# Group-normalised single-head self-attention with output projection and residual, four images

A Trainium2 kernel in raw Bass, and a series of changes to it. Each change is traced through the code, then its result is given.

The kernel processes four images of 128 channels by 1024 positions. For each it applies a four-group normalisation, projects queries, keys and folded value-output weights, computes softmax attention in eight blocks of 128 queries, and adds the bias and the input. The tensor engine does the statistics sums, projections, scores, transposes and mixing in PSUM. ScalarE takes exponentials and the rounded heads of split operands, VectorE takes maxima, tails and results, Pool builds constants and scales probabilities, and the sync queue loads and stores. `y` is one SBUF buffer rewritten for every image, `probs` is a ring of four blocks, and `projected` and `mixed` are single PSUM banks that first also hold the normalisation sums. Each compute engine runs a prologue, a `Fori` loop of three trips and an epilogue, and counting semaphores order all accesses between engines.

## The reference

~~~python
import numpy as np
import jax
import jax.numpy as jnp
def _softmax(x, axis=-1):
    return jax.nn.softmax(x, axis=axis)
def _gelu(x):
    return jax.nn.gelu(x, approximate=True)
def _silu(x):
    return jax.nn.silu(x)
def _sigmoid(x):
    return jax.nn.sigmoid(x)
def _layernorm(x, axis=-1, eps=1e-05):
    m = jnp.mean(x, axis=axis, keepdims=True)
    v = jnp.var(x, axis=axis, keepdims=True)
    return (x - m) / jnp.sqrt(v + eps)
def _scatter_add(tgt, idx, src, axis=0):
    return tgt.at[idx].add(src)
def _segment_sum(src, seg, n):
    return jax.ops.segment_sum(src, seg, n)
kernel_name = 'mk_conv_seq_d1_conv_nchw256_r2_398f8d'
def setup_inputs(seed: int=0):
    np.random.seed(seed)
    _w = jnp.asarray
    def _rec_inputs():
        import jax
        import jax.numpy as jnp
        _gk = jax.random.key(seed)
        x = -0.0002928 + 1 * jax.random.normal(jax.random.fold_in(_gk, 1), (4, 128, 32, 32), jnp.float32)
        return x
    x = _rec_inputs()
    def _L0_conv_setup():
        import jax, jax.numpy as jnp
        import numpy as np
        EPS = 1e-05
        N_GROUPS = 4
        key = jax.random.key(seed)
        ks = jax.random.split(key, 4)
        B, C, H, W = (4, 128, 32, 32)
        x = jax.random.normal(ks[0], (B, C, H, W), dtype=jnp.float32)
        gn_gamma = jnp.ones((C,), dtype=jnp.float32)
        gn_beta = jnp.zeros((C,), dtype=jnp.float32)
        w_qkv = jax.random.normal(ks[1], (3 * C, C), dtype=jnp.float32) / np.sqrt(C)
        b_qkv = jnp.zeros((3 * C,), dtype=jnp.float32)
        w_out = jax.random.normal(ks[2], (C, C), dtype=jnp.float32) / np.sqrt(C)
        b_out = jnp.zeros((C,), dtype=jnp.float32)
        return {'x': x, 'gn_gamma': gn_gamma, 'gn_beta': gn_beta, 'w_qkv': w_qkv, 'b_qkv': b_qkv, 'w_out': w_out, 'b_out': b_out}
    _L0_conv_all = _L0_conv_setup()
    _L0_conv_in = {k: v for k, v in _L0_conv_all.items() if k in ('gn_gamma', 'gn_beta', 'w_qkv', 'b_qkv', 'w_out', 'b_out')}
    del _L0_conv_all
    return {'x': x, 'L0_conv_gn_gamma': _L0_conv_in['gn_gamma'], 'L0_conv_gn_beta': _L0_conv_in['gn_beta'], 'L0_conv_w_qkv': _L0_conv_in['w_qkv'], 'L0_conv_b_qkv': _L0_conv_in['b_qkv'], 'L0_conv_w_out': _L0_conv_in['w_out'], 'L0_conv_b_out': _L0_conv_in['b_out']}
def reference(x, L0_conv_gn_gamma, L0_conv_gn_beta, L0_conv_w_qkv, L0_conv_b_qkv, L0_conv_w_out, L0_conv_b_out):
    import jax
    import jax.numpy as jnp
    def _L0_conv_ref(x, gn_gamma, gn_beta, w_qkv, b_qkv, w_out, b_out):
        import jax, jax.numpy as jnp
        import numpy as np
        EPS = 1e-05
        N_GROUPS = 4
        B, C, H, W = x.shape
        N = H * W
        xg = x.reshape(B, N_GROUPS, C // N_GROUPS, H, W)
        mu = xg.mean(axis=(2, 3, 4), keepdims=True)
        var = xg.var(axis=(2, 3, 4), keepdims=True)
        y = ((xg - mu) * jax.lax.rsqrt(var + EPS)).reshape(B, C, H, W)
        y = y * gn_gamma[None, :, None, None] + gn_beta[None, :, None, None]
        qkv = jnp.einsum('bchw,dc->bdhw', y, w_qkv) + b_qkv[None, :, None, None]
        q, k, v = jnp.split(qkv, 3, axis=1)
        q = q.reshape(B, C, N).transpose(0, 2, 1)
        k = k.reshape(B, C, N)
        v = v.reshape(B, C, N).transpose(0, 2, 1)
        scores = jnp.einsum('bnc,bcm->bnm', q, k) * C ** (-0.5)
        w = jax.nn.softmax(scores, axis=-1)
        a = jnp.einsum('bnm,bmc->bnc', w, v)
        a = a.transpose(0, 2, 1).reshape(B, C, H, W)
        out = jnp.einsum('bchw,dc->bdhw', a, w_out) + b_out[None, :, None, None]
        return x + out
    def _gn(v, G=32, eps=1e-05):
        B_, C_, H_, W_ = v.shape
        g = v.reshape(B_, G, C_ // G, H_, W_)
        m = jnp.mean(g, axis=(2, 3, 4), keepdims=True)
        s = jnp.var(g, axis=(2, 3, 4), keepdims=True)
        return ((g - m) / jnp.sqrt(s + eps)).reshape(v.shape)
    def _ln_c(v, eps=1e-06):
        m = jnp.mean(v, axis=1, keepdims=True)
        s = jnp.var(v, axis=1, keepdims=True)
        return (v - m) / jnp.sqrt(s + eps)
    def _ln_t(v, eps=1e-05):
        m = jnp.mean(v, axis=-1, keepdims=True)
        s = jnp.var(v, axis=-1, keepdims=True)
        return (v - m) / jnp.sqrt(s + eps)
    def _to_tokens(v):
        B_, C_, H_, W_ = v.shape
        return v.reshape(B_, C_, H_ * W_).transpose(0, 2, 1)
    def _from_tokens(t, like):
        B_, C_, H_, W_ = like.shape
        return t.transpose(0, 2, 1).reshape(B_, C_, H_, W_)
    x = _L0_conv_ref(x, L0_conv_gn_gamma, L0_conv_gn_beta, L0_conv_w_qkv, L0_conv_b_qkv, L0_conv_w_out, L0_conv_b_out)
    return x
_drawn_inputs = setup_inputs
def setup_inputs(seed=0):
    import zlib
    import numpy as np
    out = dict(_drawn_inputs(seed))
    spreads = {'L0_conv_gn_gamma': (1.0, 0.2),
     'L0_conv_gn_beta': (0.0, 0.1),
     'L0_conv_b_qkv': (0.0, 0.1),
     'L0_conv_b_out': (0.0, 0.1)}
    factors = {}
    for name, (base, spread) in spreads.items():
        noise = np.random.default_rng([zlib.crc32(name.encode()), seed]).standard_normal(out[name].shape)
        drawn = base * np.exp(spread * noise) if base else spread * noise
        out[name] = jnp.asarray(drawn.astype(out[name].dtype))
    for name, factor in factors.items():
        out[name] = (out[name] * factor).astype(out[name].dtype)
    return out
~~~

## The kernel

This version passes the check below.

~~~python
import concourse.bass as bass
from concourse import mybir
from contextlib import ExitStack
def attention_kernel(nc, x, vectors, weights, out):
    fp32 = mybir.dt.float32
    fp32r = mybir.dt.float32r
    ALU = mybir.AluOpType
    ACT = mybir.ActivationFunctionType
    AX = mybir.AxisListType
    BATCHES, C, H, W = x.shape
    N = H * W
    GROUPS = 4
    CG = C // GROUPS
    EPS = 1e-5
    SCALE = float(C) ** -0.5
    HALF = 512
    HALVES = N // HALF
    BLOCKS = N // 128
    QB = HALF // 128
    KB = HALF // 128
    PAIR = BLOCKS // QB
    PJ = 6
    K0, Q0, K1, Q1, VA, VB = range(PJ)
    RING = 4
    x_v = x.rearrange("b c h w -> b c (h w)")
    out_v = out.rearrange("b c h w -> b c (h w)")
    ctx = ExitStack()
    with ctx:
        def sb(name, shape, dt=fp32):
            return ctx.enter_context(nc.sbuf_tensor(name, shape, dt))
        def ps(name, shape):
            return ctx.enter_context(nc.psum_tensor(name, shape, fp32))
        def sem(name):
            return ctx.enter_context(nc.semaphore(name))
        xs = sb("xs", [C, BATCHES * N])
        vecs = sb("vecs", [C, 6])
        GAMMA, BETA, BQ, BK, BV, BOUT = (vecs[:, i:i + 1] for i in range(6))
        ws = sb("ws", [128, 4, C])
        WQ_T, WK_T, WV, WOUT_T = (ws[:, i, :] for i in range(4))
        ident = sb("ident", [128, 128])
        group_mean = sb("group_mean", [128, 128])
        minus_mean = sb("minus_mean", [128, 128])
        minus_half = sb("minus_half", [128, BATCHES])
        centring = sb("centring", [128, 128])
        wq_hi, wq_lo = sb("wq_hi", [C, C], fp32r), sb("wq_lo", [C, C], fp32r)
        wk_hi, wk_lo = sb("wk_hi", [C, C], fp32r), sb("wk_lo", [C, C], fp32r)
        wv_out = sb("wv_out", [C, C])
        bq_scaled = sb("bq_scaled", [C, 1])
        out_bias = sb("out_bias", [C, 1])
        stats = sb("stats", [C, BATCHES * HALVES, 6])
        mean_var = sb("mean_var", [C, BATCHES, 2])
        spread = sb("spread", [C, BATCHES])
        var_eps = sb("var_eps", [C, BATCHES])
        rstd = sb("rstd", [C, BATCHES])
        norm_a = sb("norm_a", [C, BATCHES])
        norm_b = sb("norm_b", [C, BATCHES])
        y = sb("y", [C, N])
        y_hi, y_lo = sb("y_hi", [C, N], fp32r), sb("y_lo", [C, N], fp32r)
        y_keys = sb("y_keys", [C, N])
        q_hi, q_lo = sb("q_hi", [C, N], fp32r), sb("q_lo", [C, N], fp32r)
        k_hi, k_lo = sb("k_hi", [C, 2 * N], fp32r), sb("k_lo", [C, 2 * N], fp32r)
        v_hi, v_lo = sb("v_hi", [128, N], fp32r), sb("v_lo", [128, N], fp32r)
        neg_max = sb("neg_max", [128, BLOCKS])
        row_sum = sb("row_sum", [128, BLOCKS])
        inv_sum = sb("inv_sum", [128, BLOCKS])
        probs = sb("probs", [128, RING, N])
        pt_hi = sb("pt_hi", [128, 2, BLOCKS, HALF], fp32r)
        pt_lo = sb("pt_lo", [128, 2, BLOCKS, HALF], fp32r)
        result = sb("result", [C, 2, HALF])
        scores = ps("scores", [128, 2, N])
        turned = ps("turned", [128, 2, HALF])
        mixed = ps("mixed", [C, HALF])
        projected = ps("projected", [128, HALF])
        FIRST_BANK = (projected, mixed, turned[:, 0, :], turned[:, 1, :])
        DEV, VARIANCE = 0, 8
        s_x = [sem(f"x_loaded{b}") for b in range(BATCHES)]
        s_x_half = sem("second_half_of_first_x_loaded")
        s_w = sem("weights_loaded")
        s_vecs = sem("vectors_loaded")
        s_const = sem("constants_made")
        s_step = sem("dve_step")
        s_means = sem("channel_means_ready")
        s_gmean = sem("group_means_ready")
        s_spread = sem("channel_spreads_ready")
        s_gvar = sem("group_variances_ready")
        s_var_eps = sem("variance_eps_ready")
        s_rstd = sem("rstd_ready")
        s_norm = sem("norm_ready")
        s_w_hi = sem("weight_heads_ready")
        s_w_lo = sem("weight_tails_ready")
        s_wv = sem("folded_weights_ready")
        s_wv_out = sem("folded_weights_taken")
        s_y = sem("y_ready")
        s_y_0a = sem("first_y_left_half_ready")
        s_y_0b = sem("first_y_right_half_ready")
        s_y_hi_0 = sem("first_y_head_half_ready")
        s_y_lo_0a = sem("first_y_tail_left_half_ready")
        s_y_lo_0b = sem("first_y_tail_right_half_ready")
        s_y_hi = sem("y_head_ready")
        s_y_lo = sem("y_tail_ready")
        s_y_keys = sem("y_keys_ready")
        s_pj = sem("projected_ready")
        s_pj_hi = sem("projection_head_ready")
        s_pj_lo = sem("projection_tail_ready")
        s_scores = sem("scores_ready")
        s_max = sem("max_ready")
        s_exp = sem("exp_ready")
        s_inv = sem("inv_sum_ready")
        s_probs = sem("probs_normalised")
        s_turned = sem("probs_turned")
        s_pt_hi = sem("turned_head_ready")
        s_pt_lo = sem("turned_tail_ready")
        s_mixed = sem("mixed_chunk_done")
        s_result = sem("result_ready")
        s_stored = [sem("stored_even"), sem("stored_odd")]
        s_pool = sem("pool_go")
        block_ctx = ctx.enter_context(nc.Block())
        def wait(eng, s, value):
            if isinstance(value, int) and value <= 0:
                return
            eng.wait_ge(s, value)
        @block_ctx.sync
        def _(sp):
            sp.dma_start(xs[:, 0:HALF], x_v[0, :, 0:HALF]).then_inc(s_x[0], 16)
            sp.dma_start(ws[:, :, :], weights.rearrange("p (t c) -> p t c", t=4)).then_inc(s_w, 16)
            for b in range(1, BATCHES):
                sp.dma_start(xs[:, b * N:(b + 1) * N], x_v[b]).then_inc(s_x[b], 16)
            def store(b, g):
                sp.wait_ge(s_result, PAIR_GROUPS * b + g + 1)
                sp.dma_start(out_v[b, :, g * HALF:(g + 1) * HALF] if isinstance(b, int) else
                             out_v[bass.ds(b, 1), :, g * HALF:(g + 1) * HALF].rearrange("b c n -> (b c) n"),
                             result[:, g, :]).then_inc(s_stored[g], 16)
            with sp.Fori(0, BATCHES) as b:
                for g in range(PAIR_GROUPS):
                    store(b, g)
            for g in range(PAIR_GROUPS):
                sp.wait_ge(s_stored[g], 16 * BATCHES)
        @block_ctx.gpsimd
        def _(pool):
            pool.memset(ident[:, :], 0.0).then_inc(s_const, 1)
            pool.memset(group_mean[:, :], 0.0).then_inc(s_const, 1)
            pool.memset(minus_half[:, :], -0.5).then_inc(s_const, 1)
            pool.wait_ge(s_const, 3)
            pool.affine_select(out=ident[:, :], in_=ident[:, :], compare_op=ALU.not_equal, fill=1.0,
                               base=0, pattern=[[-1, 128]], channel_multiplier=1).then_inc(s_const, 1)
            for g in range(GROUPS):
                pool.wait_ge(s_const, 4 + g)
                pool.memset(group_mean[g * CG:(g + 1) * CG, g * CG:(g + 1) * CG], 1.0 / CG).then_inc(s_const, 1)
            pool.wait_ge(s_const, 4 + GROUPS)
            pool.tensor_tensor(centring[:, :], ident[:, :], group_mean[:, :], ALU.subtract).then_inc(s_const, 1)
            pool.tensor_scalar(minus_mean[:, :], group_mean[:, :], -1.0, None, ALU.mult).then_inc(s_const, 1)
            def rstd_of(lo, hi, n):
                pool.wait_ge(s_var_eps, n)
                pool.tensor_tensor(rstd[:, lo:hi], var_eps[:, lo:hi], minus_half[:, lo:hi],
                                   ALU.pow).then_inc(s_rstd, 1)
            def normalised_second():
                pool.wait_ge(s_norm, 2)
                pool.wait_ge(s_y_lo_0a, 1)
                pool.wait_ge(s_y_lo_0b, 1)
                pool.wait_ge(s_y_keys, 1)
                pool.tensor_scalar(y[:, :], xs[:, N:2 * N], norm_a[:, 1:2], norm_b[:, 1:2],
                                   ALU.mult, ALU.add).then_inc(s_y, 1)
            def y_tail(c):
                pool.wait_ge(s_y, c)
                pool.wait_ge(s_y_hi, c)
                pool.tensor_tensor(y_lo[:, :], y[:, :], y_hi[:, :].bitcast(fp32),
                                   ALU.subtract).then_inc(s_y_lo, 1)
            def normalise(b, i):
                pool.wait_ge(s_inv, BLOCKS * b + i + 1)
                pool.sem_inc(s_pool, 1)
                pool.tensor_scalar(probs[:, i % RING, :], probs[:, i % RING, :], inv_sum[:, i:i + 1], 1.0,
                                   ALU.mult, ALU.mult).then_inc(s_probs, 1)
            rstd_of(0, 1, 1)
            right = slice(HALF, N)
            pool.wait_ge(s_norm, 1)
            pool.tensor_scalar(y[:, right], xs[:, right], norm_a[:, 0:1], norm_b[:, 0:1],
                               ALU.mult, ALU.add).then_inc(s_y_0b, 1)
            pool.wait_ge(s_y_0b, 1)
            pool.wait_ge(s_y_hi_0, 2)
            pool.tensor_tensor(y_lo[:, right], y[:, right], y_hi[:, right].bitcast(fp32),
                               ALU.subtract).then_inc(s_y_lo_0b, 1)
            normalise(0, 0)
            normalise(0, 1)
            def steps(b, lo, hi, last=False, first=False):
                for i in range(lo, hi):
                    if i + 2 < BLOCKS:
                        normalise(b, i + 2)
                    elif not last:
                        normalise(b + 1, i + 2 - BLOCKS)
                    if first and i == 0:
                        rstd_of(1, BATCHES, 2)
                    if first and i == 2:
                        normalised_second()
                    if i == 3:
                        y_tail(b + 1)
            steps(0, 0, QB, first=True)
            with pool.Fori(0, BATCHES - 1) as b:
                steps(b, QB, BLOCKS)
                steps(b + 1, 0, QB)
            steps(BATCHES - 1, QB, BLOCKS, last=True)
        @block_ctx.scalar
        def _(act):
            act.dma_start(xs[:, HALF:N], x_v[0, :, HALF:N]).then_inc(s_x_half, 16)
            act.dma_start(vecs[:, :], vectors).then_inc(s_vecs, 16)
            def y_head(c):
                act.wait_ge(s_y, c)
                act.wait_ge(s_pj, PJ * c - PJ + Q1 + 1)
                act.activation(y_hi[:, :], y[:, :], ACT.Copy).then_inc(s_y_hi, 1)
            def keep_y(c):
                if isinstance(c, int):
                    act.wait_ge(s_y_0a, 1)
                    act.wait_ge(s_y_0b, 1)
                else:
                    act.wait_ge(s_y, c)
                if not isinstance(c, int) or c >= 1:
                    act.wait_ge(s_pj, PJ * c)
                act.activation(y_keys[:, :], y[:, :], ACT.Copy).then_inc(s_y_keys, 1)
            def projection_head(c, p, bank=projected):
                act.wait_ge(s_pj, PJ * c + p + 1)
                bank = bank[:, 0:HALF]
                if p in (K0, K1):
                    half = bass.ds(c % 2 * N + (p - K0) // 2 * HALF, HALF)
                    act.activation(k_hi[:, half], bank, ACT.Identity, bias=BK).then_inc(s_pj_hi, 1)
                elif p in (Q0, Q1):
                    half = bass.ds((p - Q0) // 2 * HALF, HALF)
                    act.activation(q_hi[:, half], bank, ACT.Identity,
                                   bias=bq_scaled[:, :]).then_inc(s_pj_hi, 1)
                else:
                    half = bass.ds((p - VA) * HALF, HALF)
                    act.activation(v_hi[:, half], bank, ACT.Copy).then_inc(s_pj_hi, 1)
            def exponentials(b, i):
                act.wait_ge(s_max, BLOCKS * b + i + 1)
                wait(act, s_turned, 2 * (BLOCKS * b + i - RING + 1))
                act.activation(probs[:, i % RING, :], scores[:, i % 2, :], ACT.Exp,
                               bias=neg_max[:, i:i + 1], accum_out=row_sum[:, i:i + 1]).then_inc(s_exp, 1)
            def turned_heads(b, i):
                g = i // QB
                if i % QB == 0:
                    wait(act, s_mixed, QB * (PAIR_GROUPS * b + g - 1))
                for j in range(2):
                    act.wait_ge(s_turned, 2 * (BLOCKS * b + i) + j + 1)
                    act.activation(pt_hi[:, g, j * KB:(j + 1) * KB, i % QB * 128:(i % QB + 1) * 128],
                                   turned[:, j, :].rearrange("p (k n) -> p k n", k=KB),
                                   ACT.Copy).then_inc(s_pt_hi, 1)
            act.wait_ge(s_w, 16)
            act.activation(wq_hi[:, :], WQ_T, ACT.Copy, scale=SCALE).then_inc(s_w_hi, 1)
            act.activation(wk_hi[:, :], WK_T, ACT.Copy).then_inc(s_w_hi, 1)
            act.wait_ge(s_norm, 1)
            for h in range(HALVES):
                half = slice(h * HALF, (h + 1) * HALF)
                act.activation(y_hi[:, half], xs[:, half], ACT.Identity, scale=norm_a[:, 0:1],
                               bias=norm_b[:, 0:1]).then_inc(s_y_hi_0, 1)
            act.wait_ge(s_w_lo, 3)
            for p in (K0, Q0, K1, Q1):
                projection_head(0, p, FIRST_BANK[p])
            exponentials(0, 0)
            exponentials(0, 1)
            keep_y(0)
            def steps(b, lo, hi, last=False, first=False):
                for i in range(lo, hi):
                    if i == 4:
                        projection_head(b, VB)
                    if i in (5, 6) and not last:
                        projection_head(b + 1, {5: Q0, 6: K1}[i])
                    if i == 3:
                        y_head(b + 1)
                    turned_heads(b, i)
                    if i == 2:
                        projection_head(b, VA)
                    if i in (4, 7) and not last:
                        projection_head(b + 1, {4: K0, 7: Q1}[i])
                    if i + 2 < BLOCKS:
                        exponentials(b, i + 2)
                    elif not last:
                        exponentials(b + 1, i + 2 - BLOCKS)
                    if i == 4 and not last:
                        keep_y(b + 1)
            steps(0, 0, QB)
            with act.Fori(0, BATCHES - 1) as b:
                steps(b, QB, BLOCKS)
                steps(b + 1, 0, QB)
            steps(BATCHES - 1, QB, BLOCKS, last=True)
        @block_ctx.vector
        def _(dve):
            steps_done = [0]
            def step(ins):
                steps_done[0] += 1
                ins.then_inc(s_step, 1)
            def own_steps():
                dve.wait_ge(s_step, steps_done[0])
            def half_stats(b, h):
                if b > 0:
                    dve.wait_ge(s_x[b], 16)
                else:
                    dve.wait_ge((s_x[0], s_x_half)[h], 16)
                step(dve.bn_stats(stats[:, b * HALVES + h, :],
                                  xs[:, b * N + h * HALF:b * N + (h + 1) * HALF]))
            def channel_stats(lo, hi):
                own_steps()
                for b in range(lo, hi):
                    mm = dve.bn_aggr(mean_var[:, b, :], stats[:, b * HALVES:(b + 1) * HALVES, :]
                                     .rearrange("p a k -> p (a k)"))
                    mm.then_inc(s_means, 1)
            def channel_spreads(lo, hi, n, sums):
                dve.wait_ge(s_gmean, n)
                for b in range(lo, hi):
                    deviation = sums[:, DEV + b:DEV + b + 1]
                    mm = dve.scalar_tensor_tensor(out=spread[:, b:b + 1], in0=deviation, scalar=deviation,
                                                  in1=mean_var[:, b, 1:2], op0=ALU.mult, op1=ALU.add)
                    mm.then_inc(s_spread, 1)
            def variances(lo, hi, n, sums):
                dve.wait_ge(s_gvar, n)
                dve.tensor_scalar(var_eps[:, lo:hi], sums[:, VARIANCE + lo:VARIANCE + hi], EPS, None,
                                  ALU.add).then_inc(s_var_eps, 1)
            def coefficients(lo, hi, n, minus_means):
                dve.wait_ge(s_rstd, n)
                step(dve.tensor_scalar(norm_a[:, lo:hi], rstd[:, lo:hi], GAMMA, None, ALU.mult))
                own_steps()
                for b in range(lo, hi):
                    mm = dve.scalar_tensor_tensor(out=norm_b[:, b:b + 1], in0=minus_means[:, b:b + 1], scalar=norm_a[:, b:b + 1],
                                                  in1=BETA, op0=ALU.mult, op1=ALU.add)
                    if b == hi - 1:
                        mm.then_inc(s_norm, 1)
                    else:
                        step(mm)
            def normalised(c, source):
                dve.wait_ge(s_y_lo, c - 1)
                dve.wait_ge(s_y_keys, c)
                dve.tensor_scalar(y[:, :], xs[:, bass.ds(source * N, N)], norm_a[:, bass.ds(source, 1)],
                                  norm_b[:, bass.ds(source, 1)], ALU.mult, ALU.add).then_inc(s_y, 1)
            def projection_tail(c, p, bank=projected):
                dve.wait_ge(s_pj_hi, PJ * c + p + 1)
                bank = bank[:, 0:HALF]
                if p in (K0, K1):
                    half = bass.ds(c % 2 * N + (p - K0) // 2 * HALF, HALF)
                    dve.scalar_tensor_tensor(out=k_lo[:, half], in0=bank, scalar=BK,
                                             in1=k_hi[:, half].bitcast(fp32), op0=ALU.add,
                                             op1=ALU.subtract).then_inc(s_pj_lo, 1)
                elif p in (Q0, Q1):
                    half = bass.ds((p - Q0) // 2 * HALF, HALF)
                    dve.scalar_tensor_tensor(out=q_lo[:, half], in0=bank, scalar=bq_scaled[:, :],
                                             in1=q_hi[:, half].bitcast(fp32), op0=ALU.add,
                                             op1=ALU.subtract).then_inc(s_pj_lo, 1)
                else:
                    half = bass.ds((p - VA) * HALF, HALF)
                    dve.tensor_tensor(v_lo[:, half], bank, v_hi[:, half].bitcast(fp32),
                                      ALU.subtract).then_inc(s_pj_lo, 1)
            def maximum(b, i):
                dve.wait_ge(s_scores, BLOCKS * b + i + 1)
                dve.tensor_reduce(neg_max[:, i:i + 1], scores[:, i % 2, :], AX.X, ALU.max,
                                  negate=True).then_inc(s_max, 1)
            def inverse_sum(b, i):
                dve.wait_ge(s_exp, BLOCKS * b + i + 1)
                dve.reciprocal(inv_sum[:, i:i + 1], row_sum[:, i:i + 1]).then_inc(s_inv, 1)
            def turned_tails(b, i):
                g = i // QB
                for j in range(2):
                    dve.wait_ge(s_pt_hi, 2 * (BLOCKS * b + i) + j + 1)
                    at = (slice(None), g, slice(j * KB, (j + 1) * KB), slice(i % QB * 128, (i % QB + 1) * 128))
                    dve.tensor_tensor(pt_lo[at], turned[:, j, :].rearrange("p (k n) -> p k n", k=KB),
                                      pt_hi[at].bitcast(fp32), ALU.subtract).then_inc(s_pt_lo, 1)
            def results(b, g, bank=mixed):
                group = PAIR_GROUPS * b + g
                dve.wait_ge(s_mixed, QB * (group + 1))
                if not isinstance(b, int) or b >= 1:
                    dve.wait_ge(s_stored[g], 16 * b)
                dve.scalar_tensor_tensor(out=result[:, g, :], in0=bank[:, :], scalar=out_bias[:, :],
                                         in1=xs[:, bass.ds(b * N + g * HALF, HALF)], op0=ALU.add,
                                         op1=ALU.add).then_inc(s_result, 1)
            half_stats(0, 0)
            half_stats(0, 1)
            channel_stats(0, 1)
            channel_spreads(0, 1, 1, projected)
            dve.wait_ge(s_w_hi, 1)
            dve.scalar_tensor_tensor(out=wq_lo[:, :], in0=WQ_T, scalar=SCALE,
                                     in1=wq_hi[:, :].bitcast(fp32), op0=ALU.mult,
                                     op1=ALU.subtract).then_inc(s_w_lo, 1)
            variances(0, 1, 1, projected)
            dve.wait_ge(s_w_hi, 2)
            dve.tensor_tensor(wk_lo[:, :], WK_T, wk_hi[:, :].bitcast(fp32),
                              ALU.subtract).then_inc(s_w_lo, 1)
            dve.wait_ge(s_vecs, 16)
            coefficients(0, 1, 1, mixed)
            left = slice(0, HALF)
            dve.wait_ge(s_norm, 1)
            dve.tensor_scalar(y[:, left], xs[:, left], norm_a[:, 0:1], norm_b[:, 0:1],
                              ALU.mult, ALU.add).then_inc(s_y_0a, 1)
            dve.tensor_scalar(bq_scaled[:, :], BQ, SCALE, None, ALU.mult).then_inc(s_w_lo, 1)
            dve.wait_ge(s_y_0a, 1)
            dve.wait_ge(s_y_hi_0, 1)
            dve.tensor_tensor(y_lo[:, left], y[:, left], y_hi[:, left].bitcast(fp32),
                              ALU.subtract).then_inc(s_y_lo_0a, 1)
            dve.wait_ge(s_wv, 1)
            dve.tensor_copy(wv_out[:, :], scores[:, 1, 0:C]).then_inc(s_wv_out, 1)
            dve.tensor_tensor(out_bias[:, :], scores[:, 1, C:C + 1], BOUT, ALU.add).then_inc(s_wv_out, 1)
            half_stats(1, 0)
            half_stats(1, 1)
            projection_tail(0, K0, FIRST_BANK[K0])
            projection_tail(0, Q0, FIRST_BANK[Q0])
            projection_tail(0, K1, FIRST_BANK[K1])
            maximum(0, 0)
            projection_tail(0, Q1, FIRST_BANK[Q1])
            half_stats(2, 0)
            inverse_sum(0, 0)
            maximum(0, 1)
            half_stats(2, 1)
            inverse_sum(0, 1)
            half_stats(3, 0)
            half_stats(3, 1)
            channel_stats(1, BATCHES)
            def steps(b, lo, hi, last=False, first=False):
                for i in range(lo, hi):
                    ahead = (b, i + 2) if i + 2 < BLOCKS else (b + 1, i + 2 - BLOCKS)
                    if i == 4:
                        projection_tail(b, VB)
                    if i == 6 and not last:
                        projection_tail(b + 1, K1)
                        turned_tails(b, i)
                    if i + 2 < BLOCKS or not last:
                        maximum(*ahead)
                    if i == 5 and not last:
                        projection_tail(b + 1, Q0)
                    if i != 6 or last:
                        turned_tails(b, i)
                    if i == 2:
                        projection_tail(b, VA)
                    if i == 4 and not last:
                        projection_tail(b + 1, K0)
                    if i + 2 < BLOCKS or not last:
                        inverse_sum(*ahead)
                    if i == 7:
                        results(b, 0)
                    if i == 7 and not last:
                        projection_tail(b + 1, Q1)
                    if first and i == 0:
                        channel_spreads(1, BATCHES, 2, mixed)
                        variances(1, BATCHES, 2, mixed)
                    if first and i == 1:
                        coefficients(1, BATCHES, 2, projected)
                    if i == 2 and not first:
                        normalised(b + 1, (b + 1) % BATCHES)
                    if i == 3 and not first:
                        results(b - 1, 1)
            steps(0, 0, QB, first=True)
            with dve.Fori(0, BATCHES - 1) as b:
                steps(b, QB, BLOCKS)
                steps(b + 1, 0, QB)
            steps(BATCHES - 1, QB, BLOCKS, last=True)
            results(BATCHES - 1, 1, projected)
        @block_ctx.tensor
        def _(pe):
            def group_means(lo, hi, sums):
                pe.wait_ge(s_means, hi)
                pe.matmul(sums[:, DEV + lo:DEV + hi], centring[:, :], mean_var[:, lo:hi, 0],
                          start=True, stop=True).then_inc(s_gmean, 1)
            def group_variances(lo, hi, sums, minus_means):
                pe.matmul(minus_means[:, lo:hi], minus_mean[:, :], mean_var[:, lo:hi, 0],
                          start=True, stop=True)
                pe.wait_ge(s_spread, hi)
                pe.matmul(sums[:, VARIANCE + lo:VARIANCE + hi], group_mean[:, :], spread[:, lo:hi],
                          start=True, stop=True).then_inc(s_gvar, 1)
            def split_product(to, w_hi, w_lo, m_hi, m_lo):
                pe.matmul(to, w_hi, m_hi, start=True, stop=False)
                pe.matmul(to, w_hi, m_lo, start=False, stop=False)
                return pe.matmul(to, w_lo, m_hi, start=False, stop=True)
            def projection(c, p, bank=projected):
                if bank is projected:
                    wait(pe, s_pj_lo, PJ * c + p)
                if p == K0 and not isinstance(c, int):
                    pe.wait_ge(s_y_lo, c)
                if p in (K0, K1, Q0, Q1):
                    h = p // 2
                    w_hi, w_lo = (wk_hi, wk_lo) if p in (K0, K1) else (wq_hi, wq_lo)
                    half = slice(h * HALF, (h + 1) * HALF)
                    mm = split_product(bank[:, 0:HALF], w_hi[:, :], w_lo[:, :], y_hi[:, half], y_lo[:, half])
                else:
                    if p == VA:
                        pe.wait_ge(s_y_keys, c + 1)
                    for j in range(KB):
                        key = ((p - VA) * KB + j) * 128
                        mm = pe.matmul(projected[:, j * 128:(j + 1) * 128], y_keys[:, key:key + 128],
                                       wv_out[:, :], start=True, stop=True)
                mm.then_inc(s_pj, 1)
            def block_scores(b, i):
                if i == 0:
                    pe.wait_ge(s_pj_lo, PJ * b + K1 + 1)
                if i == QB:
                    pe.wait_ge(s_pj_lo, PJ * b + Q1 + 1)
                wait(pe, s_exp, BLOCKS * b + i - 1)
                query = slice(i * 128, (i + 1) * 128)
                keys = [bass.ds(b % 2 * N + h * HALF, HALF) for h in range(HALVES)]
                to = [scores[:, i % 2, h * HALF:(h + 1) * HALF] for h in range(HALVES)]
                for h in range(HALVES):
                    pe.matmul(to[h], q_hi[:, query], k_hi[:, keys[h]], start=True, stop=False)
                    pe.matmul(to[h], q_hi[:, query], k_lo[:, keys[h]], start=False, stop=False)
                for h in range(HALVES):
                    mm = pe.matmul(to[h], q_lo[:, query], k_hi[:, keys[h]], start=False, stop=True)
                mm.then_inc(s_scores, 1)
            def turn(b, i):
                pe.wait_ge(s_probs, BLOCKS * b + i + 1)
                for j in range(2):
                    wait(pe, s_pt_lo, 2 * (BLOCKS * b + i - 1) + j + 1)
                    for k in range(KB):
                        key = (j * KB + k) * 128
                        mm = pe.transpose(turned[:, j, k * 128:(k + 1) * 128],
                                          probs[:, i % RING, key:key + 128], ident[:, :])
                    mm.then_inc(s_turned, 1)
            def mix(b, g, chunk, bank=mixed):
                group = PAIR_GROUPS * b + g
                if chunk == 0 and bank is mixed:
                    wait(pe, s_result, group)
                if chunk % 2 == 0:
                    pe.wait_ge(s_pt_lo, 2 * (QB * group + QB - 1) + chunk // 2 + 1)
                    if g == 0:
                        pe.wait_ge(s_pj_lo, PJ * b + (VA, VB)[chunk // 2] + 1)
                for k in range(PAIR * chunk, PAIR * (chunk + 1)):
                    channels = slice(k * 128, (k + 1) * 128)
                    pe.matmul(bank[:, :], v_hi[:, channels], pt_hi[:, g, k, :], start=(k == 0), stop=False)
                    pe.matmul(bank[:, :], v_hi[:, channels], pt_lo[:, g, k, :], start=False, stop=False)
                    mm = pe.matmul(bank[:, :], v_lo[:, channels], pt_hi[:, g, k, :], start=False,
                                   stop=(k == BLOCKS - 1))
                mm.then_inc(s_mixed, 1)
            pe.wait_ge(s_const, 6 + GROUPS)
            group_means(0, 1, projected)
            group_variances(0, 1, projected, mixed)
            pe.wait_ge(s_w, 16)
            pe.wait_ge(s_vecs, 16)
            pe.matmul(scores[:, 1, 0:C], WV, WOUT_T, start=True, stop=True)
            pe.matmul(scores[:, 1, C:C + 1], WOUT_T, BV, start=True, stop=True).then_inc(s_wv, 1)
            for _ in range(WARM):
                pe.transpose(scores[:, 0, 0:128], ident[:, :], ident[:, :])
            pe.wait_ge(s_norm, 1)
            pe.wait_ge(s_w_lo, 2)
            halves = [slice(h * HALF, (h + 1) * HALF) for h in range(HALVES)]
            to = [bank[:, 0:HALF] for bank in FIRST_BANK]
            def head_products(p, w_hi, w_lo):
                pe.matmul(to[p], w_hi[:, :], y_hi[:, halves[p // 2]], start=True, stop=False)
                pe.matmul(to[p], w_lo[:, :], y_hi[:, halves[p // 2]], start=False, stop=False)
            def tail_product(p, w_hi):
                pe.matmul(to[p], w_hi[:, :], y_lo[:, halves[p // 2]], start=False, stop=True).then_inc(s_pj, 1)
            pe.wait_ge(s_y_hi_0, 1)
            head_products(K0, wk_hi, wk_lo)
            head_products(Q0, wq_hi, wq_lo)
            pe.wait_ge(s_y_lo_0a, 1)
            tail_product(K0, wk_hi)
            tail_product(Q0, wq_hi)
            pe.wait_ge(s_y_hi_0, 2)
            head_products(K1, wk_hi, wk_lo)
            pe.wait_ge(s_y_lo_0b, 1)
            tail_product(K1, wk_hi)
            head_products(Q1, wq_hi, wq_lo)
            tail_product(Q1, wq_hi)
            to = [scores[:, 0, half] for half in halves]
            query = slice(0, 128)
            pe.wait_ge(s_pj_hi, Q0 + 1)
            pe.matmul(to[0], q_hi[:, query], k_hi[:, halves[0]], start=True, stop=False)
            pe.wait_ge(s_pj_lo, K0 + 1)
            pe.matmul(to[0], q_hi[:, query], k_lo[:, halves[0]], start=False, stop=False)
            pe.wait_ge(s_pj_hi, K1 + 1)
            pe.matmul(to[1], q_hi[:, query], k_hi[:, halves[1]], start=True, stop=False)
            pe.wait_ge(s_pj_lo, Q0 + 1)
            pe.matmul(to[0], q_lo[:, query], k_hi[:, halves[0]], start=False, stop=True)
            pe.matmul(to[1], q_lo[:, query], k_hi[:, halves[1]], start=False, stop=False)
            pe.wait_ge(s_pj_lo, K1 + 1)
            pe.matmul(to[1], q_hi[:, query], k_lo[:, halves[1]], start=False, stop=True).then_inc(s_scores, 1)
            pe.wait_ge(s_wv_out, 2)
            block_scores(0, 1)
            def steps(b, lo, hi, last=False, first=False):
                for i in range(lo, hi):
                    scored = (b, i + 2) if i + 2 < BLOCKS else (b + 1, i + 2 - BLOCKS)
                    ahead = i + 2 < BLOCKS or not last
                    if i == 6 and not last:
                        projection(b + 1, K1)
                    elif ahead:
                        block_scores(*scored)
                    if i == 5 and not last:
                        projection(b + 1, Q0)
                    turn(b, i)
                    if first and i == 0:
                        group_means(1, BATCHES, mixed)
                        group_variances(1, BATCHES, mixed, projected)
                    if first and i == 2:
                        pe.wait_ge(s_norm, 2)
                    if i == 2:
                        projection(b, VA)
                    if i in (4, 7) and not last:
                        projection(b + 1, {4: K0, 7: Q1}[i])
                    if i >= QB:
                        mix(b, 0, i - QB)
                    elif not first:
                        mix(b - 1, 1, i)
                    if i == 6 and ahead:
                        block_scores(*scored)
                    if i == 3:
                        projection(b, VB)
            steps(0, 0, QB, first=True)
            with pe.Fori(0, BATCHES - 1) as b:
                steps(b, QB, BLOCKS)
                steps(b + 1, 0, QB)
            steps(BATCHES - 1, QB, BLOCKS, last=True)
            for chunk in range(QB):
                mix(BATCHES - 1, 1, chunk, projected)
WARM = 12
PAIR_GROUPS = 2
_N = 'L0_conv_'
def kernel(**inputs):
    import numpy as _np
    import concourse.bacc as _bacc
    from concourse import mybir as _mybir
    from concourse.bass_utils import run_bass_kernel_spmd as _run
    x = _np.ascontiguousarray(inputs['x'])
    c = x.shape[1]
    wq, wk, wv = _np.asarray(inputs[_N + 'w_qkv']).reshape(3, c, c)
    bq, bk, bv = _np.asarray(inputs[_N + 'b_qkv']).reshape(3, c)
    vectors = _np.ascontiguousarray(_np.stack(
        [inputs[_N + 'gn_gamma'], inputs[_N + 'gn_beta'], bq, bk, bv, inputs[_N + 'b_out']], axis=1))
    weights = _np.ascontiguousarray(_np.concatenate(
        [wq.T, wk.T, wv, _np.asarray(inputs[_N + 'w_out']).T], axis=1))
    nc = _bacc.Bacc("TRN2", target_bir_lowering=False, num_devices=1)
    arrays, args = {}, []
    for name, a in (("x", x), ("vectors", vectors), ("weights", weights)):
        arrays[f"in_{name}_dram"] = a
        args.append(nc.dram_tensor(f"in_{name}_dram", a.shape, _mybir.dt.from_np(a.dtype), kind="ExternalInput").ap())
    args.append(nc.dram_tensor("out_0_dram", x.shape, _mybir.dt.float32, kind="ExternalOutput").ap())
    attention_kernel(nc, *args)
    r = _run(nc, [arrays], core_ids=[0])
    return r.results[0]["out_0_dram"]
~~~

## The check

Each version is built for the chip and then run in the instruction-level simulator with its race detector on. The run must end, and the outputs must be finite and agree with the reference within bounds. A version can fail by a data race (a PSUM bank conflict among them), a semaphore race, a deadlock, NaN or inf, wrong values, a read of memory that it has not written, or a refusal by the build. The simulator fills memory that was never written with NaN and refuses most reads of bytes that still belong to an earlier tile.

## Change 1, to the kernel above

~~~diff
--- before.py
+++ after.py
@@ -72,7 +72,7 @@
         mixed = ps("mixed", [C, HALF])
         projected = ps("projected", [128, HALF])
         FIRST_BANK = (projected, mixed, turned[:, 0, :], turned[:, 1, :])
-        DEV, VARIANCE = 0, 8
+        DEV, MINUS_MEAN, VARIANCE = 0, 8, 16
         s_x = [sem(f"x_loaded{b}") for b in range(BATCHES)]
         s_x_half = sem("second_half_of_first_x_loaded")
         s_w = sem("weights_loaded")
@@ -153,13 +153,18 @@
                 pool.wait_ge(s_var_eps, n)
                 pool.tensor_tensor(rstd[:, lo:hi], var_eps[:, lo:hi], minus_half[:, lo:hi],
                                    ALU.pow).then_inc(s_rstd, 1)
-            def normalised_second():
-                pool.wait_ge(s_norm, 2)
-                pool.wait_ge(s_y_lo_0a, 1)
-                pool.wait_ge(s_y_lo_0b, 1)
-                pool.wait_ge(s_y_keys, 1)
-                pool.tensor_scalar(y[:, :], xs[:, N:2 * N], norm_a[:, 1:2], norm_b[:, 1:2],
-                                   ALU.mult, ALU.add).then_inc(s_y, 1)
+            def normalised(c, source):
+                if isinstance(c, int) and c == 1:
+                    pool.wait_ge(s_norm, 2)
+                    pool.wait_ge(s_y_lo_0a, 1)
+                    pool.wait_ge(s_y_keys, 1)
+                    pool.wait_ge(s_y_lo_0b, 1)
+                else:
+                    pool.wait_ge(s_y_lo, c - 1)
+                    pool.wait_ge(s_y_keys, c)
+                    pool.sem_inc(s_pool, 1)
+                pool.tensor_scalar(y[:, :], xs[:, bass.ds(source * N, N)], norm_a[:, bass.ds(source, 1)],
+                                   norm_b[:, bass.ds(source, 1)], ALU.mult, ALU.add).then_inc(s_y, 1)
             def y_tail(c):
                 pool.wait_ge(s_y, c)
                 pool.wait_ge(s_y_hi, c)
@@ -189,8 +194,8 @@
                         normalise(b + 1, i + 2 - BLOCKS)
                     if first and i == 0:
                         rstd_of(1, BATCHES, 2)
-                    if first and i == 2:
-                        normalised_second()
+                    if i == 2:
+                        normalised(b + 1, (b + 1) % BATCHES)
                     if i == 3:
                         y_tail(b + 1)
             steps(0, 0, QB, first=True)
@@ -312,22 +317,17 @@
                 dve.wait_ge(s_gvar, n)
                 dve.tensor_scalar(var_eps[:, lo:hi], sums[:, VARIANCE + lo:VARIANCE + hi], EPS, None,
                                   ALU.add).then_inc(s_var_eps, 1)
-            def coefficients(lo, hi, n, minus_means):
+            def coefficients(lo, hi, n, sums):
                 dve.wait_ge(s_rstd, n)
                 step(dve.tensor_scalar(norm_a[:, lo:hi], rstd[:, lo:hi], GAMMA, None, ALU.mult))
                 own_steps()
                 for b in range(lo, hi):
-                    mm = dve.scalar_tensor_tensor(out=norm_b[:, b:b + 1], in0=minus_means[:, b:b + 1], scalar=norm_a[:, b:b + 1],
-                                                  in1=BETA, op0=ALU.mult, op1=ALU.add)
+                    mm = dve.scalar_tensor_tensor(out=norm_b[:, b:b + 1], in0=sums[:, MINUS_MEAN + b:MINUS_MEAN + b + 1],
+                                                  scalar=norm_a[:, b:b + 1], in1=BETA, op0=ALU.mult, op1=ALU.add)
                     if b == hi - 1:
                         mm.then_inc(s_norm, 1)
                     else:
                         step(mm)
-            def normalised(c, source):
-                dve.wait_ge(s_y_lo, c - 1)
-                dve.wait_ge(s_y_keys, c)
-                dve.tensor_scalar(y[:, :], xs[:, bass.ds(source * N, N)], norm_a[:, bass.ds(source, 1)],
-                                  norm_b[:, bass.ds(source, 1)], ALU.mult, ALU.add).then_inc(s_y, 1)
             def projection_tail(c, p, bank=projected):
                 dve.wait_ge(s_pj_hi, PJ * c + p + 1)
                 bank = bank[:, 0:HALF]
@@ -380,7 +380,7 @@
             dve.tensor_tensor(wk_lo[:, :], WK_T, wk_hi[:, :].bitcast(fp32),
                               ALU.subtract).then_inc(s_w_lo, 1)
             dve.wait_ge(s_vecs, 16)
-            coefficients(0, 1, 1, mixed)
+            coefficients(0, 1, 1, projected)
             left = slice(0, HALF)
             dve.wait_ge(s_norm, 1)
             dve.tensor_scalar(y[:, left], xs[:, left], norm_a[:, 0:1], norm_b[:, 0:1],
@@ -436,9 +436,7 @@
                         channel_spreads(1, BATCHES, 2, mixed)
                         variances(1, BATCHES, 2, mixed)
                     if first and i == 1:
-                        coefficients(1, BATCHES, 2, projected)
-                    if i == 2 and not first:
-                        normalised(b + 1, (b + 1) % BATCHES)
+                        coefficients(1, BATCHES, 2, mixed)
                     if i == 3 and not first:
                         results(b - 1, 1)
             steps(0, 0, QB, first=True)
@@ -453,8 +451,8 @@
                 pe.wait_ge(s_means, hi)
                 pe.matmul(sums[:, DEV + lo:DEV + hi], centring[:, :], mean_var[:, lo:hi, 0],
                           start=True, stop=True).then_inc(s_gmean, 1)
-            def group_variances(lo, hi, sums, minus_means):
-                pe.matmul(minus_means[:, lo:hi], minus_mean[:, :], mean_var[:, lo:hi, 0],
+            def group_variances(lo, hi, sums):
+                pe.matmul(sums[:, MINUS_MEAN + lo:MINUS_MEAN + hi], minus_mean[:, :], mean_var[:, lo:hi, 0],
                           start=True, stop=True)
                 pe.wait_ge(s_spread, hi)
                 pe.matmul(sums[:, VARIANCE + lo:VARIANCE + hi], group_mean[:, :], spread[:, lo:hi],
@@ -522,7 +520,7 @@
                 mm.then_inc(s_mixed, 1)
             pe.wait_ge(s_const, 6 + GROUPS)
             group_means(0, 1, projected)
-            group_variances(0, 1, projected, mixed)
+            group_variances(0, 1, projected)
             pe.wait_ge(s_w, 16)
             pe.wait_ge(s_vecs, 16)
             pe.matmul(scores[:, 1, 0:C], WV, WOUT_T, start=True, stop=True)
@@ -578,9 +576,7 @@
                     turn(b, i)
                     if first and i == 0:
                         group_means(1, BATCHES, mixed)
-                        group_variances(1, BATCHES, mixed, projected)
-                    if first and i == 2:
-                        pe.wait_ge(s_norm, 2)
+                        group_variances(1, BATCHES, mixed)
                     if i == 2:
                         projection(b, VA)
                     if i in (4, 7) and not last:
~~~

The change moves the per-batch normalisation of `y` from the vector engine to `normalised` on Pool, puts the negated means at `MINUS_MEAN` in the same bank as `DEV` and `VARIANCE`, and drops the tensor engine's second `s_norm` wait. Two things are to be checked: whether the `minus_mean` matmul and `channel_spreads` may share `sums` unordered, and whether `mixed` stays unwritten until `coefficients` has read it.

`group_means(0, 1, projected)` raises `s_gmean` on its own matmul. The `minus_mean` matmul of `group_variances(0, 1, projected)` comes next with no wait before it, since `pe.wait_ge(s_spread, hi)` stands after it. It writes column 8 of `projected`. On VectorE, `channel_spreads(0, 1, 1, projected)` starts once `s_gmean` is 1 and reads column 0. `projected` has 512 fp32 columns, 2048 bytes per partition, so both accesses fall in one bank on all 128 partitions. The PSUM page of the Trainium skill states that a TensorE write and a VectorE read of one bank and quadrant collide even at disjoint columns. With `s_gmean` at 1 both may run, and no line orders them.

After step 0, `mixed` is next written by `mix(0, 0, 0)` at step 4. Ahead of it `projection(1, K0)` waits for `s_y_lo` at 1, from `y_tail(1)`, which follows `normalised(1, 1)`, which waits for `s_norm` at 2. That place holds.

The same unordered pair recurs on `mixed` for batches 1 to 3, but batch 0 meets it earlier, on `projected`.

Verdict: it fails with a data race.

Result: the version failed with a data race.

~~~text
PsumBankConflict: PSUM bank conflict (core 0): DVE READ(projected) and the earlier PE WRITE(projected) both use PSUM bank 7, partitions 0-31, and nothing orders them: the earlier instruction is PE instruction #2 and engine DVE is only synchronized with PE instructions through #1. Two engines may not access one 2048-byte PSUM bank within the same 32-partition quadrant at the same time, reads included and whether or not their bytes overlap (here partitions 0-127 on PE and 0-127 on DVE): the bank is one single-ported RAM per partition and the hardware does not arbitrate. On trn2 the NEFF runs to completion and NRT reports TRAINIUM_NC_ERROR_TYPE_PSUM_COLLISION (NRT_EXEC_COMPLETED_WITH_ERR, code 1004), a colliding read can return corrupted data and a colliding Activation or DVE write is mostly dropped; measured for every pairing of a PE write, an Activation read or write and a DVE read or write in one block, clean across quadrants and across banks. Order the two with a semaphore wait, or put them on different banks. (neuron-cc's scheduler fences such pairs, in a pass concourse does not run; Tile serializes the accesses to each PSUM bank.)
[cut]
~~~

## Change 2, to the kernel above

~~~diff
--- before.py
+++ after.py
@@ -153,13 +153,18 @@
                 pool.wait_ge(s_var_eps, n)
                 pool.tensor_tensor(rstd[:, lo:hi], var_eps[:, lo:hi], minus_half[:, lo:hi],
                                    ALU.pow).then_inc(s_rstd, 1)
-            def normalised_second():
-                pool.wait_ge(s_norm, 2)
-                pool.wait_ge(s_y_lo_0a, 1)
-                pool.wait_ge(s_y_lo_0b, 1)
-                pool.wait_ge(s_y_keys, 1)
-                pool.tensor_scalar(y[:, :], xs[:, N:2 * N], norm_a[:, 1:2], norm_b[:, 1:2],
-                                   ALU.mult, ALU.add).then_inc(s_y, 1)
+            def normalised(c, source):
+                if isinstance(c, int) and c == 1:
+                    pool.wait_ge(s_norm, 2)
+                    pool.wait_ge(s_y_lo_0a, 1)
+                    pool.wait_ge(s_y_keys, 1)
+                    pool.wait_ge(s_y_lo_0b, 1)
+                else:
+                    pool.wait_ge(s_y_lo, c - 1)
+                    pool.wait_ge(s_y_keys, c)
+                    pool.sem_inc(s_pool, 1)
+                pool.tensor_scalar(y[:, :], xs[:, bass.ds(source * N, N)], norm_a[:, bass.ds(source, 1)],
+                                   norm_b[:, bass.ds(source, 1)], ALU.mult, ALU.add).then_inc(s_y, 1)
             def y_tail(c):
                 pool.wait_ge(s_y, c)
                 pool.wait_ge(s_y_hi, c)
@@ -189,8 +194,8 @@
                         normalise(b + 1, i + 2 - BLOCKS)
                     if first and i == 0:
                         rstd_of(1, BATCHES, 2)
-                    if first and i == 2:
-                        normalised_second()
+                    if i == 2:
+                        normalised(b + 1, (b + 1) % BATCHES)
                     if i == 3:
                         y_tail(b + 1)
             steps(0, 0, QB, first=True)
~~~

The change replaces Pool's `normalised_second` with a general `normalised` that Pool calls at `i == 2` of every batch, and leaves the vector engine's code as it was. Two things are to be checked: whether Pool's waits on `s_y_lo` and `s_y_keys` cover every reader of the old `y`, and whether each batch's `y` is written, and `s_y` raised, exactly once.

The old `y` of batch `c - 1` is read by `y_head` and `keep_y` on ScalarE and by `y_tail` on Pool. `y_tail(c - 1)` brings `s_y_lo` to `c - 1`. `keep_y(0)` brings `s_y_keys` to 1, so a count of `c` means `keep_y(c - 1)` is done, and `y_head(c - 1)` precedes it on ScalarE's queue. For `c == 1` the two half tails and `s_y_keys` at 1 do the same. The readers are covered.

VectorE still runs `normalised(b + 1, (b + 1) % BATCHES)` under `if i == 2 and not first`. In the first `Fori` trip, `steps(b + 1, 0, QB)` reaches `i == 2` on both engines with `c` of 2 and source 2. Each waits for `s_y_lo` at 1 and `s_y_keys` at 2, then writes all 1024 columns of `y`. Neither waits for the other, so two writes of `y` are unordered; equal values do not order them.

`s_y` goes wrong too: it stands at 1 before, either writer makes it 2 and lets `y_head(2)` start beside the other, and both make it 3, which already satisfies batch 3's wait.

Verdict: it fails with a data race.

Result: the version failed with a data race.

~~~text
RaceCondition: Single-core race (core 0)
WRITE(y) without proper synchronization with prior op WRITE(y) which is DVE instruction #92, but this WRITE is only synchronized with DVE instructions through #91.
Prior Instruction I-828 : DVE TensorScalarPtr out=[dt.float32@y_set:[[1024, 128], [1, 1024]]] in=[dt.float32@xs_set:R[DVE_tmp_835][[4096, 128], [1, 1024]], dt.float32@norm_a_set:R[DVE_tmp_839][[4, 128], [1, 1]], dt.float32@norm_b_set:R[DVE_tmp_841][[4, 128], [1, 1]]] op0=AluOpType.mult reverse0=False op1=AluOpType.add reverse1=False apply_transpose=False is_tensor_scalar_addr=False is_scalar_tensor_tensor=False is_tensor_tensor_scan=False negate_second_output=False  update:S[y_ready]++1
[cut]
~~~

## Change 3, to the kernel above

~~~diff
--- before.py
+++ after.py
@@ -72,7 +72,7 @@
         mixed = ps("mixed", [C, HALF])
         projected = ps("projected", [128, HALF])
         FIRST_BANK = (projected, mixed, turned[:, 0, :], turned[:, 1, :])
-        DEV, VARIANCE = 0, 8
+        DEV, MINUS_MEAN, VARIANCE = 0, 8, 16
         s_x = [sem(f"x_loaded{b}") for b in range(BATCHES)]
         s_x_half = sem("second_half_of_first_x_loaded")
         s_w = sem("weights_loaded")
~~~

The change adds a column constant `MINUS_MEAN` of 8 and moves `VARIANCE` from 8 to 16. Two things are to be checked: whether the matmul in `group_variances` and the read in `variances` both take their columns from `VARIANCE` and stay within one bank, and whether `coefficients` still reads the `minus_means` columns that `group_variances` writes.

The last matmul of `group_variances` writes `sums[:, VARIANCE + lo:VARIANCE + hi]`, and `variances` reads the same slice by the same name. With `VARIANCE` at 16 this is column 16 of `projected` for batch 0 and columns 17 to 19 of `mixed` for batches 1 to 3. A bank holds 512 fp32 columns, and `DEV` uses only columns 0 to 3. The matmul raises `s_gvar` to 1 and then 2, and `variances` waits for exactly these counts. Both ends move together and stay in one bank.

`MINUS_MEAN` occurs in no slice. `group_variances` writes `minus_means[:, lo:hi]`, and `coefficients` reads `minus_means[:, b:b + 1]` over the same range: column 0 of `mixed`, then columns 1 to 3 of `projected`. The TensorE page of the Trainium skill says matmuls complete in program order, so the chain `s_gvar`, `s_var_eps`, `s_rstd` covers the earlier `minus_mean` matmul too. The next writers of these banks wait for `s_norm`: the head products of `Q0` into `mixed` for 1, and `projection(b, VA)` into `projected` for 2. Each read finds its own means.

Verdict: it passes the check.

Result: the version passed the check.

## Change 4, on top of change 3

~~~diff
--- before.py
+++ after.py
@@ -153,13 +153,18 @@
                 pool.wait_ge(s_var_eps, n)
                 pool.tensor_tensor(rstd[:, lo:hi], var_eps[:, lo:hi], minus_half[:, lo:hi],
                                    ALU.pow).then_inc(s_rstd, 1)
-            def normalised_second():
-                pool.wait_ge(s_norm, 2)
-                pool.wait_ge(s_y_lo_0a, 1)
-                pool.wait_ge(s_y_lo_0b, 1)
-                pool.wait_ge(s_y_keys, 1)
-                pool.tensor_scalar(y[:, :], xs[:, N:2 * N], norm_a[:, 1:2], norm_b[:, 1:2],
-                                   ALU.mult, ALU.add).then_inc(s_y, 1)
+            def normalised(c, source):
+                if isinstance(c, int) and c == 1:
+                    pool.wait_ge(s_norm, 2)
+                    pool.wait_ge(s_y_lo_0a, 1)
+                    pool.wait_ge(s_y_keys, 1)
+                    pool.wait_ge(s_y_lo_0b, 1)
+                else:
+                    pool.wait_ge(s_y_lo, c - 1)
+                    pool.wait_ge(s_y_keys, c)
+                    pool.sem_inc(s_pool, 1)
+                pool.tensor_scalar(y[:, :], xs[:, bass.ds(source * N, N)], norm_a[:, bass.ds(source, 1)],
+                                   norm_b[:, bass.ds(source, 1)], ALU.mult, ALU.add).then_inc(s_y, 1)
             def y_tail(c):
                 pool.wait_ge(s_y, c)
                 pool.wait_ge(s_y_hi, c)
@@ -189,8 +194,8 @@
                         normalise(b + 1, i + 2 - BLOCKS)
                     if first and i == 0:
                         rstd_of(1, BATCHES, 2)
-                    if first and i == 2:
-                        normalised_second()
+                    if i == 2:
+                        normalised(b + 1, (b + 1) % BATCHES)
                     if i == 3:
                         y_tail(b + 1)
             steps(0, 0, QB, first=True)
@@ -312,13 +317,13 @@
                 dve.wait_ge(s_gvar, n)
                 dve.tensor_scalar(var_eps[:, lo:hi], sums[:, VARIANCE + lo:VARIANCE + hi], EPS, None,
                                   ALU.add).then_inc(s_var_eps, 1)
-            def coefficients(lo, hi, n, minus_means):
+            def coefficients(lo, hi, n, sums):
                 dve.wait_ge(s_rstd, n)
                 step(dve.tensor_scalar(norm_a[:, lo:hi], rstd[:, lo:hi], GAMMA, None, ALU.mult))
                 own_steps()
                 for b in range(lo, hi):
-                    mm = dve.scalar_tensor_tensor(out=norm_b[:, b:b + 1], in0=minus_means[:, b:b + 1], scalar=norm_a[:, b:b + 1],
-                                                  in1=BETA, op0=ALU.mult, op1=ALU.add)
+                    mm = dve.scalar_tensor_tensor(out=norm_b[:, b:b + 1], in0=sums[:, MINUS_MEAN + b:MINUS_MEAN + b + 1],
+                                                  scalar=norm_a[:, b:b + 1], in1=BETA, op0=ALU.mult, op1=ALU.add)
                     if b == hi - 1:
                         mm.then_inc(s_norm, 1)
                     else:
@@ -436,9 +441,7 @@
                         channel_spreads(1, BATCHES, 2, mixed)
                         variances(1, BATCHES, 2, mixed)
                     if first and i == 1:
-                        coefficients(1, BATCHES, 2, projected)
-                    if i == 2 and not first:
-                        normalised(b + 1, (b + 1) % BATCHES)
+                        coefficients(1, BATCHES, 2, mixed)
                     if i == 3 and not first:
                         results(b - 1, 1)
             steps(0, 0, QB, first=True)
@@ -453,8 +456,8 @@
                 pe.wait_ge(s_means, hi)
                 pe.matmul(sums[:, DEV + lo:DEV + hi], centring[:, :], mean_var[:, lo:hi, 0],
                           start=True, stop=True).then_inc(s_gmean, 1)
-            def group_variances(lo, hi, sums, minus_means):
-                pe.matmul(minus_means[:, lo:hi], minus_mean[:, :], mean_var[:, lo:hi, 0],
+            def group_variances(lo, hi, sums):
+                pe.matmul(sums[:, MINUS_MEAN + lo:MINUS_MEAN + hi], minus_mean[:, :], mean_var[:, lo:hi, 0],
                           start=True, stop=True)
                 pe.wait_ge(s_spread, hi)
                 pe.matmul(sums[:, VARIANCE + lo:VARIANCE + hi], group_mean[:, :], spread[:, lo:hi],
@@ -522,7 +525,7 @@
                 mm.then_inc(s_mixed, 1)
             pe.wait_ge(s_const, 6 + GROUPS)
             group_means(0, 1, projected)
-            group_variances(0, 1, projected, mixed)
+            group_variances(0, 1, projected)
             pe.wait_ge(s_w, 16)
             pe.wait_ge(s_vecs, 16)
             pe.matmul(scores[:, 1, 0:C], WV, WOUT_T, start=True, stop=True)
@@ -578,9 +581,7 @@
                     turn(b, i)
                     if first and i == 0:
                         group_means(1, BATCHES, mixed)
-                        group_variances(1, BATCHES, mixed, projected)
-                    if first and i == 2:
-                        pe.wait_ge(s_norm, 2)
+                        group_variances(1, BATCHES, mixed)
                     if i == 2:
                         projection(b, VA)
                     if i in (4, 7) and not last:
~~~

The change gives Pool every `y` normalisation after the first batch, places the negated means at `MINUS_MEAN` beside the other sums, and drops the tensor engine's second `s_norm` wait. Two things are to be checked: whether each `coefficients` call names the bank that the matching `group_variances` call filled, and whether the `minus_mean` matmul may write `sums` while `channel_spreads` reads it.

`group_variances(0, 1, projected)` now writes the negated mean of batch 0 to `sums[:, MINUS_MEAN + lo:MINUS_MEAN + hi]`, column 8 of `projected`. The vector engine's line for batch 0 is still `coefficients(0, 1, 1, mixed)`, and the new body reads `sums[:, MINUS_MEAN + b:MINUS_MEAN + b + 1]`, column 8 of `mixed`. The calls for batches 1 to 3 both name `mixed` and agree. For batch 0 nothing has written `mixed`: the earlier matmuls all go to `projected` or `scores`. The first write of `mixed` is the `Q0` product through `FIRST_BANK`, behind `pe.wait_ge(s_norm, 1)`, and `s_norm` is first raised by this `coefficients` call. The read therefore always meets unwritten PSUM; on a chip it would take leftovers into `norm_b`.

The `minus_mean` matmul follows `group_means` with no wait, while `channel_spreads` reads the same bank of `projected` after `s_gmean` alone. That pair is unordered, a second fault. On a chip, whether that pair meets depends on timing, whereas the read of unwritten `mixed` comes under every timing.

Verdict: it reads memory that it has not written, or goes out of bounds.

Result: the version read memory that it had not written, or went out of bounds.

~~~text
RuntimeError: Attempt to read data for psum tensor mixed (id: 3) accessed memory that's uninitialized
~~~

## Change 5, to the kernel above

~~~diff
--- before.py
+++ after.py
@@ -436,7 +436,7 @@
                         channel_spreads(1, BATCHES, 2, mixed)
                         variances(1, BATCHES, 2, mixed)
                     if first and i == 1:
-                        coefficients(1, BATCHES, 2, projected)
+                        coefficients(1, BATCHES, 2, mixed)
                     if i == 2 and not first:
                         normalised(b + 1, (b + 1) % BATCHES)
                     if i == 3 and not first:
~~~

The change makes the second `coefficients` call, for batches 1 to `BATCHES - 1`, take its `minus_means` argument from `mixed` instead of `projected`. Two things are to be checked: whether the columns `lo:hi` of `mixed` hold the negated group means when that call reads them, and whether the tensor engine leaves `mixed` unwritten until the read is done.

`group_means(1, BATCHES, mixed)` writes `sums[:, DEV + lo:DEV + hi]` with `DEV` 0, which is columns 1 to 3 of `mixed`: the product with `centring`, each channel's mean minus its group's mean. `group_variances(1, BATCHES, mixed, projected)` puts the negated group means in columns 1 to 3 of `projected` and the variances in columns 9 to 11 of `mixed`. Its `start=True` leaves the other data of the bank alone, since by the Trainium skill's PSUM page it clears bits and not data. So `minus_means[:, b:b + 1]` taken from `mixed` holds the deviation, and `norm_b` misses its value by the channel mean times `norm_a`.

The tensor engine waits for `s_norm` at 2 in step 2, and `mix(0, 0, 0)` first rewrites `mixed` in step 4, so the read is ordered; it is the contents that are wrong.

A channel mean over 1024 unit-normal values is near 0.03. Softmax rows sum to 1, so the offset in the values passes undiminished through `wv_out` into every position of batches 1, 2 and 3, beside outputs of size near 1. That is far above rounding.

Verdict: it gives wrong values.

Result: the version gave wrong values.

~~~text
output 0 (4, 128, 32, 32): relative error 2.720e-02 (under 2e-2 is asked for); farthest at (2, 28, 14, 28): -0.16803771257400513 for -0.2689717411994934
~~~
